# A change to a kernel

A Trainium2 kernel in raw Bass. Each change is traced through the code before it is run; then its result is given, and at the end why.

## The inputs

From the reference program:

~~~python
kernel_name = 'mk_gnn_preln_d4_gnn_r16_1abbb4'
~~~

The reference program's inputs, by name, type and shape:

~~~text
x: float32 [3125, 128]
src: int32 [100000]
dst: int32 [100000]
edge_attr_64: float32 [100000, 64]
edge_weight: float32 [100000]
L0_gnn_W: float32 [3, 128, 128]
L0_gnn_a_src: float32 [3, 128]
L0_gnn_a_dst: float32 [3, 128]
L0_gnn_b: float32 [3, 128]
L1_gnn_mW1: float32 [320, 128]
L1_gnn_mb1: float32 [128]
L1_gnn_mW2: float32 [128, 128]
L1_gnn_mb2: float32 [128]
L1_gnn_mW3: float32 [128, 128]
L1_gnn_mb3: float32 [128]
L1_gnn_uW1: float32 [256, 128]
L1_gnn_ub1: float32 [128]
L1_gnn_uW2: float32 [128, 128]
L1_gnn_ub2: float32 [128]
L1_gnn_gamma: float32 [128]
L1_gnn_beta: float32 [128]
L2_gnn_Wl0: float32 [128, 128]
L2_gnn_bl0: float32 [128]
L2_gnn_Wr0: float32 [128, 128]
L2_gnn_br0: float32 [128]
L2_gnn_att0: float32 [4, 32]
L2_gnn_bias0: float32 [128]
L2_gnn_g0: float32 [128]
L2_gnn_b0: float32 [128]
L2_gnn_Wl1: float32 [128, 128]
L2_gnn_bl1: float32 [128]
L2_gnn_Wr1: float32 [128, 128]
L2_gnn_br1: float32 [128]
L2_gnn_att1: float32 [4, 32]
L2_gnn_bias1: float32 [128]
L2_gnn_g1: float32 [128]
L2_gnn_b1: float32 [128]
L3_gnn_W1: float32 [128, 128]
L3_gnn_b1: float32 [128]
L3_gnn_g1: float32 [128]
L3_gnn_be1: float32 [128]
L3_gnn_W2: float32 [128, 128]
L3_gnn_b2: float32 [128]
L3_gnn_g2: float32 [128]
L3_gnn_be2: float32 [128]
~~~

## The kernel

This version passes the check below. Parts that the changes do not touch are left out, as marked.

~~~python
import concourse.bass as bass
from concourse import mybir
from contextlib import ExitStack, contextmanager
F32 = mybir.dt.float32
I32 = mybir.dt.int32
BF16 = mybir.dt.bfloat16
ALU = mybir.AluOpType
ACT = mybir.ActivationFunctionType
AX = mybir.AxisListType
N = 3125
E = 100000
D = 128
P = 128
BN = 128
NB = (N + BN - 1) // BN
NODES = NB * BN
REST = N - (NB - 1) * BN
CELLS = NB
TG = 4
GE = TG * P
NG = (E + NB * (GE - 1)) // GE
SLOTS = NG * GE
ET = 784
LT = E - (P - 1) * ET
HT = 16
# ... lines 26 to 29 left out
SC_T = 8
# ... lines 31 to 34 left out
PARTS = 3
# ... lines 36 to 40 left out
PB = 16
# ... lines 42 to 52 left out
    def sb(name, shape, dt=F32):
        return ctx.enter_context(nc.sbuf_tensor(f"{name}_{nc.next_id()}", shape, dt))
    def pb(name, shape, dt=F32):
        return ctx.enter_context(nc.psum_tensor(f"{name}_{nc.next_id()}", shape, dt))
# ... lines 57 to 70 left out
def pipeline(nc, eng, c, depth, step):
    def blocks(g, n):
        if c is None:
            return [None] * n
        _, values = nc.values_load_multi_w_load_instructions(
            c.gblk[0:1, bass.ds(g, n)], engines=[eng.engine], min_val=0, max_val=NB - 1,
            skip_runtime_bounds_check_because="the sort counts the blocks that end before a group, NB - 1 at most")
# ... lines 78 to 92 left out
def sort_edges(nc, c, src, dst, w, ea, recs):
    with ExitStack() as ctx:
        sb, pb = buffers(nc, ctx)
# ... lines 96 to 98 left out
        before = sb("before", [CELLS, ET + 1, NB])
        base = sb("base", [CELLS, NB])
        gend = sb("gend", [CELLS, NB])
        count_cells(nc, c, src, dst, w, recs, vals, meta, iota32, before, base, gend)
        scatter_records(nc, c, ea, recs, vals, meta, iota32, before, base, gend)
# ... lines 104 to 108 left out
def count_cells(nc, c, src, dst, w, recs, vals, meta, iota32, before, base, gend):
    with ExitStack() as ctx:
        sb, pb = buffers(nc, ctx)
        FR = SLOTS // P // 16
# ... lines 113 to 121 left out
        hot = [sb(f"hot{k}", [P, HT, 2, 32], BF16) for k in range(2)]
# ... lines 123 to 127 left out
        with phase(nc, "edges_in", "src_in", "w_in", "blanked", "blank_set", "consts", "cleared", "v", "vals_ready",
# ... lines 129 to 131 left out
            with nc.Block() as block:
                @block.sync
                def _(sp):
# ... lines 135 to 139 left out
                    for k in range(16):
                        rows = P * FR
                        sp.dma_start(recs[k * rows:(k + 1) * rows, :].rearrange("(p a) f -> p a f", p=P),
# ... lines 143 to 145 left out
                def _(g):
                    g.iota(iota32[:, :], [[1, 32]], base=0, channel_multiplier=0,
# ... lines 148 to 151 left out
                    g.affine_select(out=upper[:, :], in_=upper[:, :], compare_op=ALU.is_gt, fill=0.0,
                                    base=0, pattern=[[1, CELLS]], channel_multiplier=-1).then_inc(consts, 1)
# ... lines 154 to 158 left out
                    g.memset(before[:, 0:1, :], 0.0).then_inc(blank_set, 1)
                @block.vector
                def _(ve):
# ... lines 162 to 174 left out
                    def seen(q):
                        ve.wait_ge(counts_out, SEG * (q + 1))
                        for b in range(NB):
                            if q:
                                start = before[:, q * SEG * HT, b:b + 1]
                                ve.wait_ge(v, before_seg)
                            span = before[:, q * SEG * HT + 1:(q + 1) * SEG * HT + 1, b]
                            ins = ve.tensor_tensor_scan(span, ones[:, :], span, start if q else 0.0, ALU.mult, ALU.add)
                        return step(ins)
                    before_seg = 0
                    for n in range(ET // HT):
                        wait(ve, counted, n - 1)
                        ve.tensor_tensor(hot[n % 2][:, :, :, :].rearrange("p t a j -> p (t a) j"),
                                         iota32[:, :].unsqueeze(1).to_broadcast([P, 2 * HT, 32]),
                                         vals[:, n * HT:(n + 1) * HT, :].rearrange("p t a -> p (t a)").unsqueeze(2)
                                         .to_broadcast([P, 2 * HT, 32]), ALU.is_equal).then_inc(hot_ready, 1)
# ... lines 191 to 193 left out
                    ve.tensor_copy(cnt[:, :], before[:, ET, :]).then_inc(tot_ready, 1)
# ... lines 195 to 200 left out
                    step(ve.tensor_tensor_scan(gend[:, :], ones[:, 0:NB], fl[:, :], 0.0, ALU.mult, ALU.add))
                    step(ve.tensor_tensor(base[:, :], gend[:, :], fl[:, :], ALU.subtract))
                    step(ve.scalar_tensor_tensor(base[:, :], base[:, :], float(GE), ps_b[:, 0, :], ALU.mult, ALU.add))
                    step(ve.tensor_copy(c.base[:, :], base[:, :]))
                    step(ve.tensor_copy(meta[:, :, 0], src_i[:, :]))
                    step(ve.scalar_tensor_tensor(meta[:, :, 3], blk_f[:, :], float(NODES), meta[:, :, 0], ALU.mult, ALU.add))
                    step(ve.tensor_scalar(low_i[:, :], dst_i[:, :], P - 1, None, ALU.bitwise_and))
                    step(ve.tensor_copy(meta[:, :, 1], low_i[:, :]))
                @block.tensor
                def _(pe):
                    for n in range(ET // HT):
                        pe.wait_ge(hot_ready, n + 1)
                        wait(pe, counts_out, n - 1)
                        for t in range(HT):
                            ins = pe.matmul(ps_h[n % 2][:, t * NB:(t + 1) * NB], hot[n % 2][:, t, 0, 0:CELLS],
                                            hot[n % 2][:, t, 1, 0:NB], start=True, stop=True)
                        ins.then_inc(counted, 1)
                    pe.wait_ge(consts, 4)
                    pe.wait_ge(tot_ready, 1)
                    pe.matmul(ps_b[:, 0, :], upper[:, :], cnt[:, :], start=True, stop=True)
                    pe.matmul(ps_b[:, 1, :], ones[:, 0:CELLS], cnt[:, :], start=True, stop=True).then_inc(cnt_ready, 1)
                @block.scalar
                def _(act):
                    for n in range(ET // HT):
                        act.wait_ge(counted, n + 1)
                        act.activation(before[:, 1 + n * HT:1 + (n + 1) * HT, :].rearrange("p t b -> p (t b)"),
# ... lines 227 to 260 stand in the diff
                def _(sp):
                    def load(i, k, last):
                        n = 2 * i + k
                        sp.wait_ge(scattered[k], i * (16 * SC_T))
                        at = bass.ds(n * SC_T, SC_T)
                        sp.dma_start(recb[k][0:112, :, 0:EF], head[0:112, at, :]).then_inc(ea_in[k], 16)
                        sp.dma_start(recb[k][112:P - 1, :, 0:EF], head[112:P - 1, at, :]).then_inc(ea_in[k], 16)
                        if last:
                            sp.dma_start(recb[k][P - 1:P, :, 0:EF], tail[:, at, :]).then_inc(ea_in[k], 16)
                    with sp.Fori(0, LT // SC_T // 2) as i:
                        for k in range(2):
                            load(i, k, True)
                    with sp.Fori(LT // SC_T // 2, BATCHES // 2) as i:
                        for k in range(2):
                            load(i, k, False)
                @block.gpsimd
                def _(g):
                    g.memset(lower[:, :], 1.0).then_inc(consts, 1)
                    g.memset(identb[:, :], 0.0).then_inc(consts, 1)
                    g.iota(gid[:, :], [[1, NG]], base=0, channel_multiplier=0,
                           allow_small_or_imprecise_dtypes=True).then_inc(consts, 1)
                    g.wait_ge(consts, 3)
                    g.affine_select(out=lower[:, :], in_=lower[:, :], compare_op=ALU.is_gt, fill=0.0,
                                    base=0, pattern=[[-1, P]], channel_multiplier=1).then_inc(consts, 1)
                    g.affine_select(out=identb[:, :], in_=identb[:, :], compare_op=ALU.not_equal, fill=1.0,
                                    base=0, pattern=[[-1, P]], channel_multiplier=1).then_inc(consts, 1)
                    g.iota(past[:, :], [[1, ET]], base=SLOTS, channel_multiplier=0,
                           allow_small_or_imprecise_dtypes=True).then_inc(consts, 1)
                    g.wait_ge(consts, 6)
                    g.affine_select(out=past[:, :], in_=past[:, :], compare_op=ALU.is_ge, fill=0.0,
                                    base=-E, pattern=[[1, ET]], channel_multiplier=ET).then_inc(consts, 1)
                    def scatter(i, k, loads):
                        n = 2 * i + k
                        g.wait_ge(ea_in[k], loads)
                        g.wait_ge(meta_in, n + 1)
                        g.wait_ge(idx_ready, n + 1)
                        g.sem_inc(begun, 1)
                        for t in range(SC_T):
                            g.indirect_dma_start(
                                out=recs[:, :], out_offset=bass.IndirectOffsetOnAxis(ap=idxb[k][:, t:t + 1], axis=0),
                                in_=recb[k][:, t, :], in_offset=None).then_inc(scattered[k], 16)
                    with g.Fori(0, LT // SC_T // 2) as i:
                        for k in range(2):
                            scatter(i, k, (i + 1) * 48)
                    with g.Fori(LT // SC_T // 2, BATCHES // 2) as i:
                        for k in range(2):
                            scatter(i, k, i * 32 + (32 + 16 * (LT // SC_T // 2)))
                    for k in range(2):
                        g.wait_ge(scattered[k], (BATCHES // 2) * 16 * SC_T)
                @block.tensor
                def _(pe):
                    pe.wait_ge(consts, 5)
                    with pe.Fori(0, BATCHES // 2) as i:
                        for k in range(2):
# ... lines 315 to 336 stand in the diff
                    with act.Fori(0, BATCHES // 2) as i:
# ... lines 338 to 362 stand in the diff
                                         iota32[:, :].unsqueeze(1).to_broadcast([P, 2 * SC_T, 32]),
                                         vals[:, bass.ds(n * SC_T, SC_T), :].rearrange("p t a -> p (t a)").unsqueeze(2)
                                         .to_broadcast([P, 2 * SC_T, 32]), ALU.is_equal).then_inc(hot_ready, 1)
                    def place(i, k):
                        n = 2 * i + k
                        ve.wait_ge(same_ready, n + 1)
                        for t in range(SC_T):
                            ins = ve.scalar_tensor_tensor(junk[:, t, :], ps_g[k][:, t, :], 2.0, lower[:, :], ALU.is_equal,
# ... lines 371 to 380 stand in the diff
                        ve.tensor_tensor(place_f[k][:, :], prior[k][:, :], rank[k][:, :], ALU.add).then_inc(placed, 1)
                        ve.wait_ge(placed, n + 1)
                        ve.tensor_tensor(idxb[k][:, :], place_f[k][:, :], past[:, bass.ds(n * SC_T, SC_T)], ALU.add).then_inc(idx_ready, 1)
                    for k in range(2):
                        ve.tensor_tensor(hot[k][:, :, :, :].rearrange("p t a j -> p (t a) j"),
                                         iota32[:, :].unsqueeze(1).to_broadcast([P, 2 * SC_T, 32]),
                                         vals[:, k * SC_T:(k + 1) * SC_T, :].rearrange("p t a -> p (t a)").unsqueeze(2)
                                         .to_broadcast([P, 2 * SC_T, 32]), ALU.is_equal).then_inc(hot_ready, 1)
                        cut(k, k)
                    with ve.Fori(0, BATCHES // 2 - 1) as i:
                        for k in range(2):
                            place(i, k)
                            mark(2 * i + k + 2, k)
                            cut(2 * i + k + 2, k)
                    for k in range(2):
                        place(BATCHES // 2 - 1, k)
                    step = chained(ve, v)
                    step(ve.memset(gsum[:, :], 0.0))
                    for b in range(NB - 1):
                        step(ve.scalar_tensor_tensor(gsum[:, :], gid[:, :], gend[0:1, b:b + 1], gsum[:, :],
                                                     ALU.is_ge, ALU.add))
                    step(ve.tensor_copy(c.gblk[:, :], gsum[:, :]))
def load_meta(nc, c, recs):
    parts = COLUMN_PARTS
    EVERY = NB // len(parts)
    with ExitStack() as ctx:
        sb, pb = buffers(nc, ctx)
# ... lines 408 to 412 left out
        at = sb("at", [P, PAIRS])
# ... lines 414 to 416 left out
        runs = sb("runs", [CELLS, P], BF16)
# ... lines 418 to 423 left out
        with phase(nc, "rows_in0", "rows_in1", "picked", "turned", "cols_out", "ident_set", "consts", "fixed", "v", "first_ready",
# ... lines 425 to 428 left out
            with nc.Block() as block:
                @block.sync
                def _(sp):
                    for n, rows in enumerate(parts):
# ... lines 433 to 440 left out
                        sp.dma_start(rb[n % 2][0:rows, :, :].rearrange("c p f -> c (p f)"), rv[n * P:n * P + rows, :]) \
# ... lines 442 to 446 left out
                def _(ve):
                    step = chained(ve, v)
                    ve.memset(c.idx[:, NG:NG + RING, :], 0)
                    def pick(n):
                        rows = parts[n]
                        ve.wait_ge(rows_in[n % 2], (n // 2 + 1) * 16)
                        for m in range(META):
                            ve.tensor_copy(c.mt[0:rows, n, m, :], rb[n % 2][0:rows, :, EF + m]).then_inc(picked, 1)
                    ve.wait_ge(consts, 7)
                    step(ve.tensor_copy(start_i[:, :], c.base[:, :]))
# ... lines 457 to 469 left out
                    ve.tensor_scalar(c.edge[:, :], cells, -1.0, float(P), ALU.add, ALU.mult)
                    ve.scalar_tensor_tensor(c.column[:, :], cells, -1.0, at[:, :], ALU.mult, ALU.add)
# ... lines 472 to 474 left out
                def _(act):
                    for n, rows in enumerate(parts):
                        act.wait_ge(turned, n + 1)
                        for m, to in enumerate((c.idx, c.dlo, c.wgt, c.dlob)):
                            cols = to[:, :, :].rearrange("p g k -> p (g k)")[:, n * P:n * P + rows]
                            ins = act.activation(cols, ps_mt[:, m if m < 3 else 1, 0:rows], ACT.Copy)
                        ins.then_inc(cols_out, 1)
                @block.tensor
                def _(pe):
                    pe.wait_ge(consts, 7)
                    pe.wait_ge(fixed, 3 * (CELLS // RUN))
                    def turn(n):
                        rows = parts[n]
# ... lines 488 to 491 left out
                        for m in range(3):
                            ins = pe.transpose(ps_mt[:, m, 0:rows], c.mt[0:rows, n, m, :], c.ident[0:rows, 0:rows])
# ... lines 494 to 510 left out
                def _(g):
                    g.iota(number[:, :], [[CELLS, NB]], base=0, channel_multiplier=1,
                           allow_small_or_imprecise_dtypes=True).then_inc(consts, 1)
                    g.iota(at[:, :], [[1, PAIRS]], base=0, channel_multiplier=0,
# ... lines 515 to 521 left out
                    for n, cell in enumerate(range(0, CELLS, RUN)):
                        g.wait_ge(consts, 7)
                        set_at(g.affine_select(out=runs[:, :], in_=runs[:, :], compare_op=ALU.not_equal, fill=1.0,
                                               base=-cell, pattern=[[0, P]], channel_multiplier=1))
                        for k in range(2):
                            set_at(g.affine_select(out=turns[k][:, :], in_=turns[k][:, :], compare_op=ALU.not_equal,
                                                   fill=float(SLOT - RUN + 1 if (n + k) % 2 else 1 - SLOT - RUN),
                                                   base=-cell, pattern=[[0, P]], channel_multiplier=1))
                    g.iota(c.iota[:, :], [[1, BN]], base=0, channel_multiplier=0,
                           allow_small_or_imprecise_dtypes=True)
                    g.iota(c.minus_p[:, :], [[0, 1]], base=0, channel_multiplier=-1,
# ... lines 533 to 536 left out
                    g.affine_select(out=c.ident[:, :], in_=c.ident[:, :], compare_op=ALU.not_equal, fill=1.0,
                                    base=0, pattern=[[-1, P]], channel_multiplier=1).then_inc(ident_set, 1)
                    g.wait_ge(ident_set, 3)
                    g.tensor_copy(c.identb[:, :], c.ident[:, :])
def spread_pairs(nc, c):
    with ExitStack() as ctx:
        sb, pb = buffers(nc, ctx)
        pick = [sb(f"pick{k}", [P, len(COLUMN_PARTS), 512]) for k in range(2)]
        mine = sb("mine", [P, len(COLUMN_PARTS)])
        left = sb("left", [P, 512])
        left2 = sb("left2", [P, 512])
        ps = [pb(f"ps_x{k}", [P, 3, 512]) for k in range(2)]
        with phase(nc, "consts", "picked", "spread", "v", "taken") as (consts, picked, spread, v, taken):
            with nc.Block() as block:
                @block.gpsimd
                def _(g):
                    g.iota(mine[:, :], [[P, len(COLUMN_PARTS)]], base=-1, channel_multiplier=1,
                           allow_small_or_imprecise_dtypes=True).then_inc(consts, 1)
                @block.vector
                def _(ve):
                    step = chained(ve, v)
                    ve.wait_ge(consts, 1)
                    def choose(a):
                        wait(ve, spread, a - 1)
                        for n in range(len(COLUMN_PARTS)):
                            ins = ve.tensor_scalar(pick[a % 2][:, n, :], c.column[:, a * 512:(a + 1) * 512], mine[:, n:n + 1],
                                                   None, ALU.is_equal)
# ... lines 564 to 566 left out
                    for a in range(3):
                        ve.wait_ge(spread, a + 1)
                        at = slice(a * 512, (a + 1) * 512)
                        ve.tensor_tensor(c.pair[:, 0, at], ps[a % 2][:, 2, :], c.edge[:, at], ALU.subtract)
                        ve.tensor_copy(c.pair[:, 1, at], ps[a % 2][:, 0, :])
                        step(ve.tensor_copy(c.pair[:, 2, at], ps[a % 2][:, 1, :]))
                        step(ve.tensor_tensor(left[:, :], ps[a % 2][:, 1, :], c.pair[:, 2, at], ALU.subtract))
                        step(ve.tensor_copy(c.pair[:, 3, at], left[:, :]))
                        step(ve.tensor_tensor(c.pair[:, 4, at], left[:, :], c.pair[:, 3, at], ALU.subtract))
# ... lines 576 to 588 left out
def dense_tiles(nc, c, counts, weights):
    BATCHES = PAIRS // PB
    with ExitStack() as ctx:
        sb, pb = buffers(nc, ctx)
        iotan = sb("iotan", [P, P, 2], BF16)
        hot = [sb(f"hot{k}", [P, 5, PB // 2, P, 2], BF16) for k in range(2)]
# ... lines 595 to 598 left out
        both = [sb(f"both{r}", [P, RUN, 2, P]) for r in range(RUN)]
# ... lines 600 to 603 left out
        with phase(nc, "consts", "hots", "hot_ready", "opened", "paired", "cleared", "copied", "begun",
# ... lines 605 to 607 left out
            with nc.Block() as block:
                @block.gpsimd
                def _(g):
# ... lines 611 to 617 left out
                    g.affine_select(out=band[:, NB, 1, :], in_=band[:, NB, 1, :], compare_op=ALU.not_equal, fill=1.0,
                                    base=0, pattern=[[-1, P]], channel_multiplier=1).then_inc(consts, 1)
                    with g.Fori(0, NB) as b:
                        for r in range(CELLS // RUN):
                            g.wait_ge(logged[r], b + 1)
                            g.wait_ge(logs_out[r], b * 16)
                            g.sem_inc(begun, 1)
                            g.tensor_tensor(none[r][:, :, :], logs[r][:, :, :], far[r][:, :, :], ALU.subtract).then_inc(masked[r], 1)
                @block.vector
                def _(ve):
                    ve.wait_ge(consts, 6)
                    def heat(n, k):
                        ve.wait_ge(paired, (n - 1) * PB)
                        at = bass.ds(n * PB, PB)
                        for m in range(5):
                            value = c.pair[:, m, at].rearrange("p (a j) -> p a j", j=2).unsqueeze(2).to_broadcast([P, PB // 2, P, 2])
                            if m < 2:
                                ve.tensor_tensor(hot[k][:, m, :, :, :], iotan[:, :, :].unsqueeze(1).to_broadcast([P, PB // 2, P, 2]), value, ALU.is_equal).then_inc(hots, 1)
# ... lines 636 to 640 left out
                    for n in range(2):
                        at = slice(n * PB, (n + 1) * PB)
                        for m in range(5):
                            value = c.pair[:, m, at].rearrange("p (a j) -> p a j", j=2).unsqueeze(2).to_broadcast([P, PB // 2, P, 2])
                            if m < 2:
                                ve.tensor_tensor(hot[n][:, m, :, :, :], iotan[:, :, :].unsqueeze(1).to_broadcast([P, PB // 2, P, 2]), value, ALU.is_equal).then_inc(hots, 1)
# ... lines 647 to 655 left out
                def _(pe):
# ... lines 657 to 663 left out
                    with pe.Fori(0, BATCHES // 2) as i:
                        for k in range(2):
# ... lines 666 to 673 left out
                            pe.sem_inc(begun, 1)
# ... lines 675 to 684 left out
                def _(act):
                    act.wait_ge(consts, 6)
                    act.wait_ge(opened, 1)
                    def clear(r, k, at):
                        act.activation(ps[:, k * SLOT:k * SLOT + RUN, :].rearrange("p q f -> p (q f)"),
                                       band[:, at, :, :].rearrange("p q a f -> p (q a f)"), ACT.Copy).then_inc(cleared, 1)
# ... lines 691 to 694 left out
                    def row(b, parity):
                        for r in range(CELLS // RUN):
# ... lines 697 to 702 left out
                            act.activation(both[r][:, :, :, :].rearrange("p q a f -> p (q a f)"),
                                           ps[:, k * SLOT:k * SLOT + RUN, :].rearrange("p q f -> p (q f)"), ACT.Copy).then_inc(copied, 1)
# ... lines 705 to 729 left out
def normalise(nc, c, x, out, relu=True, scale=None, shift=None, add_to=None, elu=False):
    with ExitStack() as ctx:
        sb, pb = buffers(nc, ctx)
# ... lines 733 to 739 left out
        rows = sb("ln_rows", [BN, 2, D])
        with phase(nc, "v", "rows_in", "var_ready", "std_ready", "coef_ready", "normed", "exped", "pre") as \
# ... lines 742 to 745 left out
            with nc.Block() as block:
                @block.sync
                def _(sp):
                    if not plain:
                        sp.dma_start(rows[:, 0, :], scale.partition_broadcast(BN)).then_inc(rows_in, 16)
                        sp.dma_start(rows[:, 1, :], shift.partition_broadcast(BN)).then_inc(rows_in, 16)
# ... lines 752 to 798 left out
        sb, pb = buffers(nc, ctx)
# ... lines 800 to 853 left out
def gather_rows(g, table, rows, idxb, idx_ready, rows_in, agg_done, begun):
    def gather(i, r):
        n = RING * i + r
        g.wait_ge(idx_ready, n + 1)
        wait(g, agg_done, n - RING + 1)
        g.sem_inc(begun, 1)
# ... lines 860 to 870 left out
def next_idx(act, c, idxb, idx_ready, rows_in, i, r):
    act.wait_ge(rows_in[r], (i + 1) * (16 * TG))
    act.activation(idxb[r][:, :], c.idx[:, bass.ds(RING * i + r + RING, 1), :], ACT.Copy).then_inc(idx_ready, 1)
def first_idx(act, c, idxb, idx_ready):
    for r in range(RING):
        act.activation(idxb[r][:, :], c.idx[:, r, :], ACT.Copy).then_inc(idx_ready, 1)
def spread_targets(pe, c, ps, g):
    for q in range(TG):
        ins = pe.matmul(ps[0:BN, q * P:(q + 1) * P], c.dlob[:, bass.ds(g, 1), q].to_broadcast([P, BN]), c.identb[:, :],
                        start=True, stop=True)
    return ins
def one_hot(ve, c, out, g, weight=None):
# ... lines 883 to 887 left out
        ins = ve.tensor_scalar(out[:, k, :], c.iota[:, :], c.dlo[:, bass.ds(g, 1), k], weight(k), ALU.is_equal, ALU.mult)
# ... lines 889 to 891 left out
def gat_pass(nc, c, counts):
    TURN = 4
    GROUPS = (NB + TURN - 1) // TURN
# ... lines 895 to 898 left out
    with ExitStack() as ctx:
        sb, pb = buffers(nc, ctx)
# ... lines 901 to 907 left out
        ps_t = [pb(f"ps_t{k}", [P, TURN, P]) for k in range(4)]
        ps_acc = [pb(f"ps_acc{k}", [P, 512]) for k in range(2)]
        width = lambda g: min(TURN, NB - g * TURN)
        with phase(nc, "logs_in0", "logs_in1", "told", "srow_a", "srow_v", "d8_ready", "bent_ready", "y_ready", "top_ready", "low_ready",
# ... lines 912 to 921 left out
            with nc.Block() as block:
# ... lines 923 to 961 left out
                def move(eng, n, to):
                    eng.wait_ge(turned, n + 1)
                    wait(eng, summed, n - 3)
                    cols = width(n % GROUPS)
                    return to(pt[n % 4][:, 0:cols, :], ps_t[n % 4][:, 0:cols, :])
                @block.scalar
                def _(act):
                    for g in range(0, GROUPS, 2):
                        act.wait_ge(told, g + 1)
                        act.activation(srow[:, g * TURN * P:(g * TURN + width(g)) * P],
                                       ps_t[g % 4][:, 0:width(g), :].rearrange("p t f -> p (t f)"), ACT.Copy).then_inc(srow_a, 1)
# ... lines 973 to 986 left out
                    for b in range(NB):
                        for g in range(0, GROUPS, 2):
                            move(act, b * GROUPS + g, lambda to, of: act.activation(to, of, ACT.Copy)).then_inc(out_a, 1)
# ... lines 990 to 994 left out
                def _(ve):
                    ve.tensor_scalar(d8[:, :], c.rows[:, :, D + 1], 1 - SLOPE, None, ALU.mult).then_inc(d8_ready, 1)
                    for g in range(1, GROUPS, 2):
                        ve.wait_ge(told, g + 1)
                        ve.tensor_copy(srow[:, g * TURN * P:(g * TURN + width(g)) * P],
                                       ps_t[g % 4][:, 0:width(g), :].rearrange("p t f -> p (t f)")).then_inc(srow_v, 1)
# ... lines 1001 to 1006 left out
                    def score(b):
# ... lines 1008 to 1014 left out
                        ve.tensor_scalar(low[b % 2][:, :], top[b % 2][:, :], -1.0, None, ALU.mult).then_inc(low_ready, 1)
# ... lines 1016 to 1034 left out
        sb, pb = buffers(nc, ctx)
# ... lines 1036 to 1062 left out
def gat_norm(nc, c, bias, out, add_to=None):
    with ExitStack() as ctx:
        sb, pb = buffers(nc, ctx)
# ... lines 1066 to 1073 left out
        with phase(nc, "v", "b_in", "z_ready", "mean_ready", "centred", "squared", "var_ready", "std_ready") as \
                (v, b_in, z_ready, mean_ready, centred, squared, var_ready, std_ready):
            with nc.Block() as block:
# ... lines 1077 to 1080 left out
                def _(ve):
# ... lines 1082 to 1087 left out
                    ve.tensor_tensor(z[:, :, :], z[:, :, :], bias_r[:, :, :].to_broadcast(full), ALU.add).then_inc(z_ready, 1)
                    ve.wait_ge(mean_ready, 1)
                    step(ve.tensor_scalar(mean[:, 0, :], ps[0][:, :], 1.0 / N, None, ALU.mult))
                    ve.tensor_tensor(z[:, :, :], z[:, :, :], mean[:, :, :].to_broadcast(full), ALU.subtract).then_inc(centred, 1)
# ... lines 1092 to 1105 left out
                def _(pe):
                    for k, (x, ready, done) in enumerate(((z, z_ready, mean_ready), (sq, squared, var_ready))):
                        pe.wait_ge(ready, 1)
                        for b in range(NB):
                            rows = BN if b < NB - 1 else REST
                            ins = pe.matmul(ps[k][:, :], c.ones[0:rows, 0:BN], x[0:rows, b, :], start=b == 0, stop=b == NB - 1)
                        ins.then_inc(done, 1)
def load_rows(nc, pairs):
    with phase(nc, "loaded") as (loaded,):
        with nc.Block() as block:
            @block.sync
            def _(sp):
                for dst, src in pairs:
                    sp.dma_start(dst, src).then_inc(loaded, 16)
                sp.wait_ge(loaded, 16 * len(pairs))
MA = D + 2
def mlp_pass(nc, c, table, recs, w1, b1, w2, b2, hots, hotts):
    with ExitStack() as ctx:
        sb, pb = buffers(nc, ctx)
        rows = [sb(f"rows{r}", [P, TG, D]) for r in range(RING)]
        feat = [sb(f"feat{r}", [P, TG, EF]) for r in range(RING)]
        idxb = [sb(f"idxb{r}", [P, TG], I32) for r in range(RING)]
        hot = [sb(f"hot{r}", [P, TG, BN]) for r in range(RING)]
        dist = sb("dist", [BN, GE])
        hott = [sb(f"hott{k}", [BN, GE], BF16) for k in range(4)]
# ... lines 1131 to 1144 left out
        with phase(nc, "idx_ready", "in0", "in1", "in2", "in3", "in4", "in5", "in6", "in7", "feat0", "feat1", "feat2", "feat3", "feat4", "feat5", "feat6", "feat7", "w_in", "ones_set",
# ... lines 1146 to 1154 left out
            with nc.Block() as block:
# ... lines 1156 to 1159 left out
                def _(sp):
# ... lines 1161 to 1169 left out
                    def store(i, r):
# ... lines 1171 to 1173 left out
                        sp.sem_inc(begun, 1)
# ... lines 1175 to 1177 left out
                        sp.sem_inc(begun, 1)
                        sp.dma_start(hotts[:, at, :].rearrange("p o f -> p (o f)"), hott[r % 4][:, :]).then_inc(hott_stored[r % 4], 16)
# ... lines 1180 to 1196 left out
                def _(pe):
                    pe.wait_ge(w_in, 64)
                    pe.wait_ge(ones_set, 2)
                    def step(stages):
# ... lines 1201 to 1225 left out
                        if first:
# ... lines 1227 to 1232 left out
                            pe.sem_inc(begun, 1)
# ... lines 1234 to 1247 left out
                def _(ve):
# ... lines 1249 to 1251 left out
                    def step(stages):
# ... lines 1253 to 1263 left out
                        if first:
# ... lines 1265 to 1267 left out
                            one_hot(ve, c, hot[r], fg).then_inc(hot_ready, 1)
# ... lines 1269 to 1271 left out
                        if last:
                            ve.wait_ge(agg_done, g + 1)
                            wait(ve, acc_done, g)
                            ve.tensor_tensor(c.acc[:, bass.ds(b, 1), 0:MA], c.acc[:, bass.ds(b, 1), 0:MA],
                                             ps_acc[k][:, 0:MA].unsqueeze(1), ALU.add).then_inc(acc_done, 1)
# ... lines 1277 to 1309 left out
TW = HEADS * HW + HEADS
# ... lines 1311 to 1316 left out
        sb, pb = buffers(nc, ctx)
# ... lines 1318 to 1370 left out
def gatv2_pass(nc, c, table, att, hots, hotts):
    TOPS = 3
    with ExitStack() as ctx:
        sb, pb = buffers(nc, ctx)
        SC = TG * HEADS
        CUT = SC + HEADS
        rows = [sb(f"rows{r}", [P, TG, TW]) for r in range(RING)]
        idxb = [sb(f"idxb{r}", [P, TG], I32) for r in range(RING)]
        hot = [sb(f"hot{r}", [P, TG, BN]) for r in range(RING)]
        hott = [sb(f"hott{r}", [BN, GE], BF16) for r in range(RING)]
# ... lines 1381 to 1400 left out
        with phase(nc, "idx_ready", "in0", "in1", "in2", "in3", "in4", "in5", "in6", "in7",
# ... lines 1402 to 1412 left out
            with nc.Block() as block:
# ... lines 1414 to 1417 left out
                def _(sp):
                    def load(i, r):
# ... lines 1420 to 1422 left out
                        sp.sem_inc(begun, 1)
                        sp.dma_start(hott[r][:, :], hotts[:, at, :].rearrange("p o f -> p (o f)")).then_inc(hots_in[r], 16)
# ... lines 1425 to 1434 left out
                def _(ve):
                    ve.tensor_tensor(picked[:, :], c.ident[:, :], att, ALU.mult).then_inc(att_set, 1)
                    ve.wait_ge(att_set, 1)
                    ve.tensor_reduce(att1[:, :], picked[:, :].rearrange("p (f h) -> p h f", h=HEADS), AX.X, ALU.add).then_inc(att_set, 1)
                    ve.wait_ge(att_set, 2)
                    ve.tensor_scalar(att4[:, :], att1[:, :], 0.8, None, ALU.mult).then_inc(att_cols, 1)
# ... lines 1441 to 1444 left out
                    def step(stages):
                        sums, weights, merge, maxima, score, _ = stages
                        if sums:
# ... lines 1448 to 1452 left out
                            ve.tensor_tensor(val[k][:, :, :, :],
                                             rows[r][:, :, 0:HEADS * HW].rearrange("p q (f h) -> p q f h", h=HEADS),
                                             p[k][:, 0:SC].rearrange("p (q h) -> p q h", q=TG).unsqueeze(2)
                                             .to_broadcast([P, TG, HW, HEADS]), ALU.mult).then_inc(val_ready, 1)
# ... lines 1457 to 1461 left out
                        if weights:
# ... lines 1463 to 1465 left out
                            ve.tensor_reduce(there[:, :].rearrange("p (q h) -> p q h", q=TG),
                                             ps_node[:, 0:PARTS * SC].rearrange("p (q m h) -> p q h m", q=TG, m=PARTS),
                                             AX.X, ALU.add).then_inc(summed, 1)
                            ve.wait_ge(summed, wg + 1)
                            ve.tensor_tensor(t[wr % 4][:, 0:SC], sc[wr][:, 0:SC], there[:, :], ALU.subtract).then_inc(t_ready, 1)
                        if score:
# ... lines 1472 to 1474 left out
                            ve.tensor_tensor(sc[sr][:, 0:SC].rearrange("p (q h) -> p q h", q=TG),
                                             ps_sc[:, 0:SC].rearrange("p (q h) -> p q h", q=TG),
                                             rows[sr][:, :, HEADS * HW:TW], ALU.add).then_inc(sc_out, 1)
# ... lines 1478 to 1482 left out
                        def top(h):
# ... lines 1484 to 1486 left out
                            ve.tensor_reduce(gtop[:, h:h + 1], ps_top[h % TOPS][:, :], AX.X, ALU.max).then_inc(topped, 1)
                        if maxima:
                            top(0)
                        if score or merge:
# ... lines 1491 to 1494 left out
                            ve.wait_ge(hi_out, n + 1)
                            wait(ve, lo_out, n)
                            ve.tensor_tensor(res[:, :], sc[cr][:, :], hi, ALU.subtract).then_inc(res_ready, 1)
                        if maxima:
                            top(1)
                        if score or merge:
                            ve.wait_ge(mid_out, n + 1)
                            ve.tensor_tensor(lo, res[:, :], mid, ALU.subtract).then_inc(lo_out, 1)
                        if maxima:
                            top(2)
                        if sums:
                            ve.wait_ge(agg_done, g + 1)
                            ve.wait_ge(faded_ok, g + 1)
                            ve.tensor_tensor(c.acc[:, bass.ds(b, 1), 0:HEADS * HW],
                                             faded[:, :, :].rearrange("p f h -> p (f h)").unsqueeze(1),
                                             ps_acc[:, 0:HEADS * HW].unsqueeze(1), ALU.add).then_inc(acc_done, 1)
                        if maxima:
# ... lines 1512 to 1516 left out
                            ve.scalar_tensor_tensor(t[mr % 4][:, SC:CUT], last, reset, new, ALU.add, ALU.subtract).then_inc(drop_ready, 1)
                    pipeline(nc, ve, c, 6, step)
                @block.scalar
                def _(act):
                    act.wait_ge(cut_set, 1)
                    first_idx(act, c, idxb, idx_ready)
                    def step(stages):
                        sums, weights, merge, maxima, score, edges = stages
                        if maxima:
# ... lines 1526 to 1528 left out
                            act.activation(srow[:, :], ps_srow[:, 0:P], ACT.Copy).then_inc(srow_out, 1)
                        if score or merge:
# ... lines 1531 to 1536 left out
                            if score:
                                act.activation(parts[ck][:, 64:P], c.digits[:, bass.ds(n, 1), :, :].rearrange("p a q j -> p (a q j)"),
                                               ACT.Copy).then_inc(dig_out, 1)
# ... lines 1540 to 1542 left out
                            act.activation(hi, sc[cr][:, :], ACT.Copy).then_inc(hi_out, 1)
# ... lines 1544 to 1551 left out
                        if score or merge:
                            act.wait_ge(res_ready, n + 1)
                            act.activation(mid, res[:, :], ACT.Copy).then_inc(mid_out, 1)
# ... lines 1555 to 1564 left out
                def _(pe):
                    pe.wait_ge(att_cols, 1)
                    def step(stages):
                        sums, weights, _, maxima, score, edges = stages
                        if maxima:
# ... lines 1570 to 1574 left out
                            pe.transpose(ps_srow[:, 0:P], parts[mr % 2][:, :], c.identb[:, :]).then_inc(srow_ready, 1)
# ... lines 1576 to 1635 left out
        sb, pb = buffers(nc, ctx)
# ... lines 1637 to 1673 left out
def gnn_kernel(nc, a, out):
# ... lines 1675 to 1686 left out
    with ExitStack() as ctx:
        sb, pb = buffers(nc, ctx)
# ... lines 1689 to 1695 left out
        c.identb = sb("identb", [P, P], BF16)
# ... lines 1697 to 1729 left out
        with ExitStack() as layer:
# ... lines 1731 to 1745 left out
            def before(ve, step):
# ... lines 1747 to 1768 left out
        with ExitStack() as layer:
# ... lines 1770 to 1781 left out
            for l in ("0", "1"):
                with ExitStack() as prep:
# ... lines 1784 to 1795 left out
                    def before(ve, step):
# ... lines 1797 to 1873 left out
~~~

## The check

Each version is built for the chip and then run in the instruction-level simulator with its race detector on. The run must end, and the outputs must be finite and agree with the reference within bounds. A version can fail by a data race, a semaphore race, a deadlock, NaN or inf, wrong values, a read of memory that it has not written, or a refusal by the build. The simulator fills memory that was never written with NaN and refuses most reads of bytes that still belong to an earlier tile.

## Change 1, to the kernel above

~~~diff
--- before.py
+++ after.py
@@ -227,34 +227,35 @@
                                        ps_h[n % 2][:, 0:HT * NB], ACT.Copy).then_inc(counts_out, 1)
 def scatter_records(nc, c, ea, recs, vals, meta, iota32, before, base, gend):
     BATCHES = ET // SC_T
+    HALF = SC_T // 2
+    ODD = 64
     with ExitStack() as ctx:
         sb, pb = buffers(nc, ctx)
         hot = [sb(f"hot{k}", [P, SC_T, 2, 32], BF16) for k in range(2)]
-        hott = [sb(f"hott{k}", [64, SC_T * P], BF16) for k in range(2)]
-        slot = [sb(f"slot{k}", [CELLS, SC_T, NB]) for k in range(2)]
-        left = sb("left", [CELLS, SC_T, NB])
-        cuts = [sb(f"cuts{k}", [CELLS, PARTS, SC_T, NB], BF16) for k in range(2)]
+        hott = [sb(f"hott{k}", [P, HALF * P], BF16) for k in range(2)]
+        slot = [sb(f"slot{k}", [ODD + CELLS, HALF, NB]) for k in range(2)]
+        cuts = [sb(f"cuts{k}", [ODD + CELLS, 2, HALF, NB], BF16) for k in range(2)]
         past = sb("past", [P, ET])
         place_f = [sb(f"place_f{k}", [P, SC_T]) for k in range(2)]
         lower = sb("lower", [P, P])
         identb = sb("identb", [P, P], BF16)
         junk = sb("junk", [P, SC_T, P])
         rank = [sb(f"rank{k}", [P, SC_T]) for k in range(2)]
-        own = sb("own", [P, SC_T, NB])
+        own = sb("own", [P, SC_T, 2, NB])
         prior = [sb(f"prior{k}", [P, SC_T]) for k in range(2)]
         recb = [sb(f"recb{k}", [P, SC_T, REC]) for k in range(2)]
         idxb = [sb(f"idxb{k}", [P, SC_T], I32) for k in range(2)]
         gid = sb("gid", [1, NG])
         gsum = sb("gsum", [1, NG])
-        ps_t = [pb(f"ps_t{k}", [64, SC_T * P], BF16) for k in range(2)]
+        ps_t = [pb(f"ps_t{k}", [P, 2 * HALF * P], BF16) for k in range(2)]
         ps_g = [pb(f"ps_g{k}", [P, SC_T, P]) for k in range(2)]
         ps_p = [pb(f"ps_p{k}", [P, SC_T, 64]) for k in range(2)]
         head = ea[0:(P - 1) * ET, :].rearrange("(p t) f -> p t f", p=P - 1)
         tail = ea[(P - 1) * ET:E, :].rearrange("(p t) f -> p t f", p=1)
         with phase(nc, "consts", "hot_ready", "turned", "hott_out", "same_ready", "prior_ready", "ranked", "owned", "prior_out",
-                   "placed", "slot_in", "hi_out", "left_out", "mid_out", "cut_ready", "idx_ready", "ea_in0", "ea_in1", "meta_in", "scattered0", "scattered1", "v", "begun") as \
+                   "placed", "slot_set", "slot_in", "hi_out", "cut_ready", "idx_ready", "ea_in0", "ea_in1", "meta_in", "scattered0", "scattered1", "v", "begun") as \
                 (consts, hot_ready, turned, hott_out, same_ready, prior_ready, ranked, owned, prior_out,
-                 placed, slot_in, hi_out, left_out, mid_out, cut_ready, idx_ready, ea_in0, ea_in1, meta_in, scattered0, scattered1, v, begun):
+                 placed, slot_set, slot_in, hi_out, cut_ready, idx_ready, ea_in0, ea_in1, meta_in, scattered0, scattered1, v, begun):
             ea_in, scattered = (ea_in0, ea_in1), (scattered0, scattered1)
             with nc.Block() as block:
                 @block.sync
@@ -315,22 +316,22 @@
                             n = 2 * i + k
                             pe.wait_ge(hot_ready, n + 1)
                             pe.sem_inc(begun, 1)
-                            for t in range(SC_T):
+                            for t in range(HALF):
                                 ins = pe.transpose(ps_t[k][:, t * P:(t + 1) * P],
-                                                   hot[k][:, t, :, :].rearrange("p a j -> p (a j)"), identb[:, :])
+                                                   hot[k][:, 2 * t:2 * t + 2, :, :].rearrange("p t a j -> p (t a j)"), identb[:, :])
                             ins.then_inc(turned, 1)
                             pe.wait_ge(hott_out, n + 1)
                             pe.wait_ge(prior_out, n)
                             for t in range(SC_T):
-                                cols = hott[k][:, t * P:(t + 1) * P]
+                                cols = hott[k][ODD * (t % 2):ODD * (t % 2) + 64, t // 2 * P:(t // 2 + 1) * P]
                                 ins = pe.matmul(ps_g[k][:, t, :], cols, cols, start=True, stop=True)
                             ins.then_inc(same_ready, 1)
                             pe.wait_ge(cut_ready, n + 1)
                             for t in range(SC_T):
-                                cols = hott[k][0:CELLS, t * P:(t + 1) * P]
-                                for m in range(PARTS):
-                                    ins = pe.matmul(ps_p[k][:, t, 0:NB], cols, cuts[k][:, m, t, :],
-                                                    start=m == 0, stop=m == PARTS - 1)
+                                rows = slice(ODD * (t % 2), ODD * (t % 2) + CELLS)
+                                ins = pe.matmul(ps_p[k][:, t, 0:2 * NB].rearrange("p (m b) -> p m b", m=2),
+                                                hott[k][rows, t // 2 * P:(t // 2 + 1) * P], cuts[k][rows, :, t // 2, :],
+                                                start=True, stop=True)
                             ins.then_inc(prior_ready, 1)
                 @block.scalar
                 def _(act):
@@ -338,25 +339,27 @@
                         for k in range(2):
                             n = 2 * i + k
                             act.wait_ge(turned, n + 1)
-                            act.activation(hott[k][:, :], ps_t[k][:, :], ACT.Copy).then_inc(hott_out, 1)
+                            act.activation(hott[k][:, :], ps_t[k][:, 0:HALF * P], ACT.Copy).then_inc(hott_out, 1)
                             act.wait_ge(scattered[k], i * (16 * SC_T))
                             act.activation(recb[k][:, :, EF:REC], meta[:, bass.ds(n * SC_T, SC_T), :],
                                            ACT.Copy).then_inc(meta_in, 1)
                 @block.vector
                 def _(ve):
                     ve.wait_ge(consts, 7)
+                    for k in range(2):
+                        ins = ve.memset(slot[k][:, :, :], 0.0)
+                    ins.then_inc(slot_set, 1)
+                    ve.wait_ge(slot_set, 1)
                     def cut(n, k):
-                        ve.tensor_tensor(slot[k][:, :, :], before[:, bass.ds(n * SC_T, SC_T), :],
-                                         base[:, :].unsqueeze(1).to_broadcast([CELLS, SC_T, NB]), ALU.add).then_inc(slot_in, 1)
+                        pairs = before[:, bass.ds(n * SC_T, SC_T), :].rearrange("c (t u) b -> c t u b", u=2)
+                        for u in range(2):
+                            ins = ve.tensor_tensor(slot[k][ODD * u:ODD * u + CELLS, :, :], pairs[:, :, u, :],
+                                                   base[:, :].unsqueeze(1).to_broadcast([CELLS, HALF, NB]), ALU.add)
+                        ins.then_inc(slot_in, 1)
                         ve.wait_ge(slot_in, n + 1)
                         ve.tensor_copy(cuts[k][:, 0, :, :], slot[k][:, :, :]).then_inc(hi_out, 1)
                         ve.wait_ge(hi_out, n + 1)
-                        ve.wait_ge(cut_ready, n)
-                        ve.tensor_tensor(left[:, :, :], slot[k][:, :, :], cuts[k][:, 0, :, :], ALU.subtract).then_inc(left_out, 1)
-                        ve.wait_ge(left_out, n + 1)
-                        ve.tensor_copy(cuts[k][:, 1, :, :], left[:, :, :]).then_inc(mid_out, 1)
-                        ve.wait_ge(mid_out, n + 1)
-                        ve.tensor_tensor(cuts[k][:, 2, :, :], left[:, :, :], cuts[k][:, 1, :, :], ALU.subtract).then_inc(cut_ready, 1)
+                        ve.tensor_tensor(cuts[k][:, 1, :, :], slot[k][:, :, :], cuts[k][:, 0, :, :], ALU.subtract).then_inc(cut_ready, 1)
                     def mark(n, k):
                         ve.wait_ge(prior_ready, n - 1)
                         ve.tensor_tensor(hot[k][:, :, :, :].rearrange("p t a j -> p (t a) j"),
@@ -371,10 +374,11 @@
                                                           ALU.mult, accum_out=rank[k][:, t:t + 1])
                         ins.then_inc(ranked, 1)
                         ve.wait_ge(prior_ready, n + 1)
-                        ve.tensor_tensor(own[:, :, :], ps_p[k][:, :, 0:NB], hot[k][:, :, 1, 0:NB], ALU.mult) \
+                        ve.tensor_tensor(own[:, :, :, :], ps_p[k][:, :, 0:2 * NB].rearrange("p t (m b) -> p t m b", m=2),
+                                         hot[k][:, :, 1, 0:NB].unsqueeze(2).to_broadcast([P, SC_T, 2, NB]), ALU.mult) \
                             .then_inc(owned, 1)
                         ve.wait_ge(owned, n + 1)
-                        ve.tensor_reduce(prior[k][:, :], own[:, :, :], AX.X, ALU.add).then_inc(prior_out, 1)
+                        ve.tensor_reduce(prior[k][:, :], own[:, :, :, :].rearrange("p t m b -> p t (m b)"), AX.X, ALU.add).then_inc(prior_out, 1)
                         ve.wait_ge(prior_out, n + 1)
                         ve.wait_ge(ranked, n + 1)
                         ve.wait_ge(scattered[k], i * (16 * SC_T))
~~~

### Trace

1. The diff, hunk by hunk.
- Buffers: `hott` becomes [128, 512] bf16, and `slot` and `cuts` become 89 partitions by 4 pairs. `left` is dropped, `own` gains a factor of 2, and `ps_t` becomes [128, 1024] bf16. Semaphores `left_out` and `mid_out` go; `slot_set` comes.
- PE: 4 transposes of 128 columns replace 8 of 64. `ps_g` matmuls read partitions 0:64 or 64:128. `ps_p` gets one matmul of 2*NB columns per t in place of three accumulating ones.
- ScalarE: the copy reads `ps_t[k][:, 0:HALF * P]`.
- VectorE: two memsets are added; `cut` is rewritten with two parts and without `ve.wait_ge(cut_ready, n)`; `own` and its reduce cover both parts.

2. PSUM space. `ps_t` holds 1024*2 = 2048 bytes, one bank each. `ps_g` is 8*128*4 = 4096 bytes, two banks each. `ps_p` is 8*64*4 = 2048 bytes, one bank each. The total is 2+4+2 = 8 banks, as before. SBUF shrinks: `hott` 2048 to 1024 bytes each, `slot` 800 to 400, `cuts` 1200 to 400, `left` gone, `own` 800 to 1600. Space closes.

3. Transpose layout. For t=0 the input is `hot[k][:, 0:2, :, :]`, 2*2*32 = 128 columns. Output partition is 64*u + 32*a + j, with u the parity. The record t=5 lands in block 5//2 = 2 at partitions 64:128, and the matmul takes `ODD * (t % 2)` = 64 and columns 256:384. The last, t=7, takes block 3, columns 384:512. The copy fills exactly 512 columns. The cell hot is a=0, so rows 64:89 are its 25 cells. Both `iota32` and `vals` fill all of `hot`, so no unwritten byte enters. Columns 512:1024 of `ps_t` are never read.

4. Do the two parts keep the value? NG = (100000 + 25*511)//512 = 220, so SLOTS = 112640, below 2^17. At 65536 and above, bf16 steps by 512; rounding to nearest leaves a residue of at most 256, and integers up to 256 fit 8 significant bits. Smaller values leave smaller residues. Example: 112639 becomes 112640 and -1. The printed base and counts are whole numbers. The third part was zero under that rounding. A truncating cast would leave up to 511 and lose a bit; the Trainium skill does not say which rounding this cast takes, and rounding to nearest is the expected one.

5. The product. `ps_p[k][:, t, 0:50]` viewed as 2 by 25 receives the high and low rows selected by a one-hot cell. `own` multiplies both by the block hot, broadcast over m, and the reduce over 50 columns gives high + low, with all other terms zero. The fp32 sum stays below 2^24. Operands have at most three free dimensions, and only one tensor input is in PSUM. The widths 50 and stride 64 do not overlap the next t.

6. Who writes slot rows 25:64? The copy reads all 89 partitions. `ve.memset(slot[k][:, :, :], 0.0)` covers both buffers, and `slot_set` rides on the second memset. The VectorE queue is strict FIFO, so the first memset is ahead of it. `ve.wait_ge(slot_set, 1)` then stands before any `cut`. The copy writes `cuts` plane 0 over 89 rows and the subtract plane 1. No NaN source is found.

7. The write to `slot[64:89]` reads `pairs` and `base` at partition 0. Both inputs start in the same quadrant, so the two-input hang condition is absent; only the output starts elsewhere, which merely holds the instruction. For n=97 the dynamic slice is 776:784, inside ET + 1 = 785 columns. Even and odd t match `(t u)`.

8. Does the removed `cut_ready` wait expose a reuse? `cut(2, 0)` follows `place(0, 0)`, which waited `prior_ready` >= 1. PE raised that after waiting `cut_ready` >= 1, which is the end of the subtract of cut 0. So reads of slot[0] by VectorE and cuts[0] by PE have ended. A middle trip, `cut(50, 0)`, follows `prior_ready` >= 49, covering batch 48. The last, `cut(97, 1)`, follows `prior_ready` >= 96, covering batch 95. It closes transitively. `left` was the only single buffer and is gone.

9. Counts within `cut`. `slot_in` rises once per batch on the u=1 add, behind the u=0 add on a FIFO queue. `hi_out` reaches n+1 before the subtract reads plane 0. `cut_ready` rises once per batch. Each semaphore has one incrementing engine, and no wait names a dropped one. PE waits `prior_out` >= n before `ps_g` and `ps_p`, so readers of earlier batches are past. `own` is rewritten only after `prior_out` has covered its reduce.

10. First-trip deadlock test. The prologue raises `hot_ready` to 2 and `cut_ready` to 2 with no wait on PE. PE batch 0 turns, ScalarE copies, PE fills `ps_g` and `ps_p`, and VectorE places. PE batch 1 waits `prior_out` >= 1, given by that place. The last batch needs `hot_ready` 98, raised by mark 97. No cycle appears.

11. Reuse of `hott`. ScalarE writes `hott[k]` for n after `turned` >= n+1. Those transposes follow the matmuls of n-2 in PE program order, and the Trainium skill, in "TensorE: Matmul & The Clock Gate", states that matmuls start and complete in that order. `ps_t[k]` of n-2 was read before `hott_out` n-1. These accesses close.

12. Row tiles. For t=0 and t=1 the `ps_g` matmuls have K=64 at start partitions 0 and 64, with both outputs in the first bank of `ps_g[k]` (t 0 to 3, 512 bytes each). The `ps_p` matmuls alternate starts 0 and 64 in one bank. "PSUM — Partial Sum Buffer" of the Trainium skill warns that two TensorE writes from different row tiles into one bank and quadrant collide on the chip. Nothing but queue order stands between t and t+1. Their bytes are disjoint, and the engine is the same. So the chip hazard is real; whether the simulator's detector models concurrent row tiles within one engine's queue is not shown by any printed line. It stays open.

13. Accumulation flags. Each `ps_p` and `ps_g` matmul has start and stop true, so nothing accumulates afterwards; clearing the bank's bits leaves neighbours' data intact. The bf16 operands share start partitions 0 or 64, legal row positions, and output columns number 50 or 128, below 512.

14. Weighing. Arithmetic, layout, initialisation and waits all hold. The riskiest access is the alternating row tile writes to one bank, a possible PSUM conflict if the detector looks for it; in the simulator, PE program order and disjoint bytes are expected to close it. The forecast is a pass, with the bank conflict as the main alternative.

Verdict before the run: it passes the check (chance of passing: 62 in 100).

### Result

The version failed with a data race.

~~~text
PsumBankConflict: PSUM bank conflict (core 0): PE WRITE(ps_g0_1666) and the earlier PE WRITE(ps_g0_1666) both use PSUM bank 2, partitions 0-31, and nothing orders them: the earlier instruction is PE instruction #791 and engine PE is only synchronized with PE instructions through #790. PSUM collision: two Tensor Engine matmuls from different row tiles (stationary operands at SBUF partitions 0 and 64, tiling mode 64x128) write the same PSUM bank quadrant (partitions 0-127 and 0-127) without ordering. The PE array runs different row tiles of one tiling mode concurrently; on trn2 this is NRT error 1004 (PSUM_COLLISION) at 4 or more fp32 columns per matmul and silently wrong sums at 1-2 columns.
Prior Instruction I-1964 :  PE Matmult wait:S[prior_out_1678]>=R[PE_tmp_1952] out=[dt.float32@ps_g0_1666_set:[[1024, 128], [1, 128]]] in=[dt.bfloat16@hott0_1641_set:[[512, 64], [1, 128]], dt.bfloat16@hott0_1641_set:[[512, 64], [1, 128]]] start_tensor_calc=True stop_tensor_calc=True tile_size=(64, 128) tile_position=(0, 0) 
Current Instruction I-1965 :  PE Matmult out=[dt.float32@ps_g0_1666_set+128:[[1024, 128], [1, 128]]] in=[dt.bfloat16@hott0_1641_set+32768:[[512, 64], [1, 128]], dt.bfloat16@hott0_1641_set+32768:[[512, 64], [1, 128]]] start_tensor_calc=True stop_tensor_calc=True tile_size=(64, 128) tile_position=(64, 0) 
~~~

## Trying a fix

Step 12 already found this: I-1964 and I-1965 are the t=0 and t=1 `ps_g0` matmuls, at tile positions (0, 0) and (64, 0), both in bank 2. The alternating `ps_p` matmuls share the slip. Each parity needs its own bank, within the full eight.

~~~diff
--- before.py
+++ after.py
@@ -250,5 +250,5 @@
         ps_t = [pb(f"ps_t{k}", [P, 2 * HALF * P], BF16) for k in range(2)]
         ps_g = [pb(f"ps_g{k}", [P, SC_T, P]) for k in range(2)]
-        ps_p = [pb(f"ps_p{k}", [P, SC_T, 64]) for k in range(2)]
+        ps_p = [pb(f"ps_p{u}", [P, 2, HALF, 64]) for u in range(2)]
         head = ea[0:(P - 1) * ET, :].rearrange("(p t) f -> p t f", p=P - 1)
         tail = ea[(P - 1) * ET:E, :].rearrange("(p t) f -> p t f", p=1)
@@ -325,10 +325,10 @@
                             for t in range(SC_T):
                                 cols = hott[k][ODD * (t % 2):ODD * (t % 2) + 64, t // 2 * P:(t // 2 + 1) * P]
-                                ins = pe.matmul(ps_g[k][:, t, :], cols, cols, start=True, stop=True)
+                                ins = pe.matmul(ps_g[k][:, t % 2 * HALF + t // 2, :], cols, cols, start=True, stop=True)
                             ins.then_inc(same_ready, 1)
                             pe.wait_ge(cut_ready, n + 1)
                             for t in range(SC_T):
                                 rows = slice(ODD * (t % 2), ODD * (t % 2) + CELLS)
-                                ins = pe.matmul(ps_p[k][:, t, 0:2 * NB].rearrange("p (m b) -> p m b", m=2),
+                                ins = pe.matmul(ps_p[t % 2][:, k, t // 2, 0:2 * NB].rearrange("p (m b) -> p m b", m=2),
                                                 hott[k][rows, t // 2 * P:(t // 2 + 1) * P], cuts[k][rows, :, t // 2, :],
                                                 start=True, stop=True)
@@ -371,11 +371,14 @@
                         ve.wait_ge(same_ready, n + 1)
                         for t in range(SC_T):
-                            ins = ve.scalar_tensor_tensor(junk[:, t, :], ps_g[k][:, t, :], 2.0, lower[:, :], ALU.is_equal,
+                            ins = ve.scalar_tensor_tensor(junk[:, t, :], ps_g[k][:, t % 2 * HALF + t // 2, :], 2.0, lower[:, :], ALU.is_equal,
                                                           ALU.mult, accum_out=rank[k][:, t:t + 1])
                         ins.then_inc(ranked, 1)
                         ve.wait_ge(prior_ready, n + 1)
-                        ve.tensor_tensor(own[:, :, :, :], ps_p[k][:, :, 0:2 * NB].rearrange("p t (m b) -> p t m b", m=2),
-                                         hot[k][:, :, 1, 0:NB].unsqueeze(2).to_broadcast([P, SC_T, 2, NB]), ALU.mult) \
-                            .then_inc(owned, 1)
+                        for u in range(2):
+                            ins = ve.tensor_tensor(own[:, :, :, :].rearrange("p (t u) m b -> p t u m b", u=2)[:, :, u, :, :],
+                                                   ps_p[u][:, k, :, 0:2 * NB].rearrange("p t (m b) -> p t m b", m=2),
+                                                   hot[k][:, :, 1, 0:NB].rearrange("p (t u) b -> p t u b", u=2)[:, :, u, :]
+                                                   .unsqueeze(2).to_broadcast([P, HALF, 2, NB]), ALU.mult)
+                        ins.then_inc(owned, 1)
                         ve.wait_ge(owned, n + 1)
                         ve.tensor_reduce(prior[k][:, :], own[:, :, :, :].rearrange("p t m b -> p t (m b)"), AX.X, ALU.add).then_inc(prior_out, 1)
~~~

Each `ps_g` and `ps_p` bank now receives one row tile only, and the total stays at eight banks. Both `k` halves now share each `ps_p` bank, but `pe.wait_ge(prior_out, n)` places the previous batch's reads before new writes. `owned` still rises once per batch. The readers follow the moved columns. The main risks are the split views of `own` and `hot`, and a fault after the first message, such as the bf16 rounding. Chance of passing: 85 in 100.

The patched version passed the check.

The run confirms the bank split: each `ps_g` and `ps_p` bank now takes one row tile, so the patch cures the fault with no wait added. The patched version was not run on a chip. It keeps the whole change and costs one more VectorE instruction per batch, as `own` is now filled in two. The `ps_p` half was not tested alone, so its need is not proven by a run.

## Why change 1 failed

The deciding rule is in "PSUM — Partial Sum Buffer" of the Trainium skill: different row tiles may not write one bank and quadrant at once, and software must order them. Before the change `hott` had 64 partitions, so every `ps_g` and `ps_p` matmul had its stationary operand at partition 0, in one row tile. A chip would be harmed: that page reports error 1004 at 4 or more fp32 columns, and these write 128.

The trace in hindsight. Step 12 found the very pair and cited the rule, then left the detector's view open. Step 14 went wrong: "PE program order and disjoint bytes are expected to close it". The rule concerns bank and quadrant, whatever the bytes, and queue order does not keep two row tiles of one tiling mode apart, because the PE array runs them concurrently. The waits of this kernel are written by hand, and none stands between these matmuls. Step 11's program order was sound for reusing `hott`, but it does not protect a bank that row tiles share.

The slice `ODD * (t % 2)` beside `ps_g[k][:, t, :]` showed it before the run.

Step 12's second place, `ps_p` with operands at 0 and 64 in one bank, is the same conflict by the rule. No run reported it, since the check stopped earlier, and the patched version no longer has it. Step 8's "`left` was the only single buffer" holds only inside `cut`: `own` and `junk` are single buffers too, though their reuse is ordered. Step 9's "Each semaphore has one incrementing engine" likewise does not hold for `begun`: both `pe.sem_inc(begun, 1)` and `g.sem_inc(begun, 1)` raise it, though no printed line waits on it. The pass agrees with the value argument of steps 4 and 5.

To carry over. When a change moves matmul operands to a second start partition (here 0 and 64), list the PSUM bank each row tile writes; two row tiles of one tiling mode in one bank and quadrant without a wait or an explicit drain between them is a fault, whatever the bytes or queue order.
